# A change to a kernel

A Trainium2 kernel in raw Bass. Each change is traced through the code before it is run; then its result is given, and at the end why.

## The kernel

This version passes the check below. Parts that the changes do not touch are left out, as marked.

~~~python
from collections import namedtuple
from contextlib import ExitStack
import concourse.bass as bass
from concourse import mybir
F32 = mybir.dt.float32
F32R = mybir.dt.float32r
BF16 = mybir.dt.bfloat16
I32 = mybir.dt.int32
ALU = mybir.AluOpType
ACT = mybir.ActivationFunctionType
AX = mybir.AxisListType.X
P = 128
# ... lines 13 to 20 left out
def build(nc, x_in, ln1_w, ln1_b, wq, bq, wk, bk, wv, bv, wo, bo, ln2_w, ln2_b,
          fc_w, fc_b, proj_w, proj_b, w_switch, b_switch, w1, b1, w2, b2, out):
    B, N, D = x_in.shape
    T = B * N
    NT = T // P
    NG = NT // GROUP
    KD = D // P
# ... lines 28 to 31 left out
    E = b_switch.shape[0]
# ... lines 33 to 50 left out
    with ExitStack() as ctx:
        def sem(name):
            return ctx.enter_context(nc.semaphore(name))
        def sems(name, n):
            return [sem(f"{name}{i}") for i in range(n)]
        def tile(stack, name, shape, dt=F32):
            return stack.enter_context(nc.sbuf_tensor(name, shape, dt))
        def tiles(stack, name, n, shape, dt=F32):
            return [tile(stack, f"{name}{i}", shape, dt) for i in range(n)]
        def f32(ap):
            return ap.bitcast(F32)
        bank = [ctx.enter_context(nc.psum_tensor(f"bank{i}", [P, 512], F32)) for i in range(8)]
        ident = tile(ctx, "ident", [P, P])
        upto = tile(ctx, "upto", [P, P], BF16)
        ones_bf = tile(ctx, "ones_bf", [P, P], BF16)
        ones_two = tile(ctx, "ones_two", [P, P], F32R)
        token_id = tile(ctx, "token_id", [P, NT], I32)
        expert_i = tile(ctx, "expert_i", [P, GROUP, E], I32)
        first_wins = tile(ctx, "first_wins", [P, GROUP, E])
        switch_w = tile(ctx, "switch_w", [P, KD, E])
        switch_all = tile(ctx, "switch_all", [P, E])
        centred = tile(ctx, "centred", [P, KD, 32])
        col_rows = E * KE + KM + 4 * KD
# ... lines 74 to 82 stand in the diff
            col_src = tile(once, "col_src", [col_rows, P])
            bias_raw = tile(once, "bias_raw", [BIASES, D])
            bias_parts = tiles(once, "bias_part", 2, [BIASES, D], F32R)
            blank = tile(once, "blank", [P, SLOTS // P, 2])
        qkv_w = tiles(ctx, "qkv_w", 2, [P, KD, 3 * D], F32R)
        o_w = tiles(ctx, "o_w", 2, [P, KD, D], F32R)
        up_w = tiles(ctx, "up_w", 2, [P, KD, HID], F32R)
        down_w = tiles(ctx, "down_w", 2, [P, KM, D], F32R)
        s_pool_const = sem("pool_const")
        s_dve_const = sem("dve_const")
        s_switch = sem("switch_loaded")
        s_cols_src = sem("cols_src_loaded")
        s_bias_raw = sem("bias_raw_loaded")
# ... lines 96 to 98 left out
        s_foldq, s_folded, s_fcb = sem("ln1_b_spread"), sem("ln_biases_folded"), sem("hidden_bias_made")
        s_bias_rows = sem("bias_rows_made")
        s_blank = sem("tables_blanked")
        s_x = sems("x_loaded", GROUP + NG - 1)
        s_mean, s_centred = sem("switch_mean"), sem("switch_centred")
        s_ast, s_art = sem("a_stats"), sem("a_roots")
        s_aturn, s_axt = sem("a_turned"), sem("a_xt_made")
        s_alog, s_alge, s_alt = sem("a_logits"), sem("a_logits_out"), sem("a_logits_turned")
        s_apick, s_aseen, s_acount = sem("a_picked"), sem("a_seen"), sem("a_counted")
        s_aexp, s_adisp, s_amark = sem("a_exped"), sem("a_dispatched"), sem("a_marked")
        s_parts = sem("a_parts")
        s_aslot = sem("a_slotted")
# ... lines 111 to 116 stand in the diff
        s_blog, s_blge, s_blt = sem("b_logits"), sem("b_logits_out"), sem("b_logits_turned")
        s_bpick, s_bexp, s_bseen, s_bcount = sem("b_picked"), sem("b_exped"), sem("b_seen"), sem("b_counted")
        s_bdisp, s_bident, s_bfac, s_bmade = sem("b_dispatched"), sem("b_numbered"), sem("b_factors"), sem("b_passed")
        s_bsent, s_bstored = sems("b_sent", 2), sems("b_stored", 2)
        one = {f: sem(f"experts_{f}") for f in ("table", "token", "stat", "root", "unit", "turned", "xt", "xtl",
                                                "up", "relu", "down", "fin", "high1", "low1")}
        expert_sems = ExpertSems(
            rows=[sems(f"experts_rows{b}", ST) for b in range(3)], sent=sems("experts_sent", 4),
            got1=sems("experts_got1", PAIRS), got2=sems("experts_got2", PAIRS), **one)
        def weight_buffers(stack, name):
            raw = tile(stack, f"{name}_raw", [P, KD, EH])
            w2s = tiles(stack, f"{name}_w2", 2, [P, KE, D])
# ... lines 129 to 152 left out
        with ExitStack() as phase:
# ... lines 154 to 156 left out
            small_a = tile(phase, "ra_small", [P, 9, NT])
# ... lines 158 to 189 left out
        with ExitStack() as mid:
# ... lines 191 to 200 left out
            x1 = tiles(mid, "x1_", 8, [P, D])
            z = tiles(mid, "z_", 5, [P, D])
            zn = tile(mid, "zn_", [P, D])
# ... lines 204 to 236 left out
        s_zn = sem("zn_made")
# ... lines 238 to 272 left out
        def passed_at(s):
            g, half = divmod(s - 20, GROUP)
            first = g * GROUP + 2 * half
            return [first, first + 1] if 0 <= g and half < 2 and first < PASSED_IN_STEPS else []
# ... lines 277 to 282 left out
                                 "(s t) (h d) -> t h s d", t=8, h=HEADS)[t]).then_inc(s_kvin[i], 16)
        def issue_queries(engine, n, t):
            i, rows = n % 2, slice(n * P, (n + 1) * P)
            engine.dma_start(queries[i][t * HD:(t + 1) * HD, :, t * HEADS:(t + 1) * HEADS],
                             qkv_rows[0, rows, :].rearrange(
                                 "(s t) (d h) -> t d s h", t=8, d=HD)[t]).then_inc(s_qin[i], 16)
        def set_of(i, j):
            return 4 * j + i
        pieces = [
            (qkv_w, KD, [(wq, 0, D), (wk, D, D), (wv, 2 * D, D)]),
            (o_w, KD, [(wo, 0, D)]),
            (up_w, KD, [(fc_w, 0, HID)]),
            (down_w, KM, [(proj_w, 0, D)]),
# ... lines 296 to 306 stand in the diff
            _, n, parts = pieces[i]
            return piece_raw[i % 2][:, 0:n * (parts[-1][1] + parts[-1][2])].rearrange("p (k n) -> p k n", k=n)
        def piece_cut(i, w, k, c, given):
            cut = w[:, k, c:c + D]
            if i == 0 and c == 0:
                return cut.rearrange("p (h d) -> p d h", h=HEADS) if given else cut.rearrange("p (d h) -> p d h", d=HD)
            return cut
        block = ctx.enter_context(nc.Block())
        @block.sync
        def _(sp):
            def load_weights(x, ex, c):
                a, b = c * 2 * P, (c + 1) * 2 * P
                if x > ex.first:
# ... lines 320 to 342 left out
            sp.dma_start(switch_all[:], b_switch.unsqueeze(0).broadcast_to([P, E])).then_inc(s_switch, 16)
# ... lines 344 to 346 left out
            sp.dma_start(table.rearrange("(p c) r -> p c r", p=P), blank[:]).then_inc(s_blank, 16)
            col_parts = [(b1.rearrange("e (m p) -> (e m) p", p=P), E * KE),
                         (fc_b.rearrange("(m p) -> m p", p=P), KM)]
            col_parts += [(v.rearrange("(m p) -> m p", p=P), KD) for v in (ln1_w, ln1_b, ln2_w, ln2_b)]
            row = 0
            for src, n in col_parts:
                sp.dma_start(col_src[row:row + n, :], src).then_inc(s_cols_src, 16)
                row += n
            for i, v in enumerate((bq, bk, bv, bo, proj_b)):
                sp.dma_start(bias_raw[i:i + 1, :], v.unsqueeze(0)).then_inc(s_bias_raw, 16)
            sp.dma_start(bias_raw[5:5 + E, :], b2).then_inc(s_bias_raw, 16)
            for c in range(PAIRS):
                load_weights(0, xa, c)
            for g in range(NG):
                if g == NG - 2:
# ... lines 362 to 369 stand in the diff
            def read_table(ex):
                sp.dma_start(ex.buf.table[:], ex.slots.rearrange("(c p) r -> p c r", p=P)).then_inc(ex.sem.table, 16)
            def load_piece(i):
                view = piece_view(i)
                if i == 2:
                    sp.wait_ge(s_folded, 1)
                for w, c, n in pieces[i][2]:
                    if i >= 2:
                        sp.wait_ge(s_wlow, chunks_through(i - 2))
                    sp.dma_start(view[:, :, c:c + n], w.rearrange("(k p) n -> p k n", p=P)).then_inc(s_piece[i], 16)
            for u in range(E * PAIRS):
                x, j = divmod(u, PAIRS)
                if x + 2 < E:
                    load_weights(x + 2, xa, j)
                if u == 0:
                    sp.wait_ge(s_atab, 4)
                    load_piece(0)
                    load_piece(1)
                elif LATE <= u < LATE + len(chunks):
# ... lines 389 to 398 stand in the diff
                    sp.wait_ge(s_xr, n - 7)
                sp.dma_start(x1[n % 8][:], mid_rows[n * P:(n + 1) * P, :]).then_inc(s_x[n % 8], 16)
            def store_grids(n):
                i, rows = n % 2, slice(n * P, (n + 1) * P)
                sp.wait_ge(s_feat, n + 1)
                sp.wait_ge(s_val, n + 1)
                sp.dma_start(qkv_rows[:, rows, :].rearrange("c p d -> p c d"),
                             feats[i][:].rearrange("p (c d) -> p c d", c=3)).then_inc(s_grid[i], 16)
            def load_keys(n):
                i, rows = n % 2, slice(n * P, (n + 1) * P)
                sp.wait_ge(s_grid[i], 16 * (n // 2 + 1))
                if n == 0:
# ... lines 411 to 430 left out
            sp.wait_ge(s_wlow, len(chunks))
            sp.wait_ge(s_folded, 2)
            for n in range(2):
                load_row(n)
            for s in range(MID_STEPS):
# ... lines 436 to 445 left out
                for n in passed_at(s)[0:1]:
# ... lines 447 to 469 left out
        def _(pool):
            pool.memset(minus_half[:], -0.5).then_inc(s_pool_const, 1)
            pool.memset(ident[:], 0.0).then_inc(s_pool_const, 1)
# ... lines 473 to 475 left out
            pool.affine_select(out=ident[:], in_=ident[:], compare_op=ALU.not_equal, fill=1.0, base=0,
# ... lines 477 to 494 left out
            def pass_factors_b(g):
# ... lines 496 to 499 left out
                pool.tensor_tensor(w, entry_b[g % 2][:, :, 1], rstd_b[g % 2][:], ALU.mult).then_inc(s_bfac, 1)
                pool.wait_ge(s_bfac, 4 * g + 1)
                pool.tensor_tensor(wm, w, mv_b[g % 2][:, :, 0], ALU.mult).then_inc(s_bfac, 1)
                pool.tensor_scalar(factor, w, 1.0, None, ALU.add).then_inc(s_bfac, 1)
                pool.wait_ge(s_bfac, 4 * g + 2)
                pool.tensor_scalar(shift, wm, -1.0, None, ALU.mult).then_inc(s_bfac, 1)
            def send(n):
                g, i = divmod(n, GROUP)
                if i == 0:
                    pool.wait_ge(s_bident, g + 1)
                    pool.wait_ge(s_bdisp, 9 * (g + 1))
                pool.indirect_dma_start(
                    table, bass.IndirectOffsetOnAxis(ap=dest_b[g % 2][:, i:i + 1], axis=0),
                    entry_b[g % 2][:, i], None, bounds_check=SLOTS - 1, oob_is_err=False).then_inc(s_bsent[g % 2], 16)
# ... lines 514 to 565 left out
            def pass_factors(b):
                these = slice(b * BATCH, (b + 1) * BATCH)
                w, wm, shift, factor = (small_a[:, 5 + i, these] for i in range(4))
                pool.wait_ge(s_adisp, 11 * b + 4)
                pool.tensor_tensor(w, fields_a[:, these, 1], rstd_a[:, these], ALU.mult).then_inc(s_apass, 1)
                pool.wait_ge(s_apass, 4 * b + 1)
                pool.tensor_tensor(wm, w, mv_a[:, these, 0], ALU.mult).then_inc(s_apass, 1)
                pool.tensor_scalar(factor, w, 1.0, None, ALU.add).then_inc(s_apass, 1)
                pool.wait_ge(s_apass, 4 * b + 2)
                pool.tensor_scalar(shift, wm, -1.0, None, ALU.mult).then_inc(s_apass, 1)
            for g in range(NG):
                roots_a(g)
                if g == 2:
                    pool.memset(f32(bias_rows[:]), 0.0).then_inc(s_pool_const, 1)
# ... lines 580 to 589 left out
            def roots_z(st, n):
                pool.wait_ge(s_stz, 2 * (n + 1))
                pool.tensor_scalar(st[:, 8:9], st[:, 7:8], EPS, None, ALU.add).then_inc(s_rsz, 1)
                pool.tensor_scalar(st[:, 9:10], st[:, 7:8], 1.0 + EPS, EPS * EPS, ALU.mult, ALU.add).then_inc(s_rsz, 1)
                pool.wait_ge(s_rsz, 3 * n + 2)
                pool.tensor_tensor(st[:, 8:10], st[:, 8:10], minus_half[:, 0:2], ALU.pow).then_inc(s_rsz, 1)
            def root(st, stat, rs, n):
                pool.wait_ge(stat, 2 * (n + 1))
                pool.tensor_scalar(st[:, 7:8], st[:, 7:8], EPS, None, ALU.add).then_inc(rs, 1)
                pool.wait_ge(rs, 2 * n + 1)
                pool.tensor_tensor(st[:, 8:9], st[:, 7:8], minus_half[:, 0:1], ALU.pow).then_inc(rs, 1)
            def low_hidden(g, m):
                u = g * KM + m
                pool.wait_ge(s_hid, 2 * (u + 1))
                if u >= 3:
                    pool.wait_ge(s_down, u - 2)
                pool.tensor_tensor(hids[1][u % 3][:], hid[u % 2][:], f32(hids[0][u % 3][:]),
                                   ALU.subtract).then_inc(s_hidl, 1)
            for i in range(4):
                pool.wait_ge(xa.sem.sent[i], 16 * (E * ST // 4))
            pool.wait_ge(xa.sem.down, E * PAIRS)
            pool.wait_ge(s_wlow, len(chunks))
            pool.wait_ge(s_folded, 2)
            for s in range(MID_STEPS):
# ... lines 614 to 619 stand in the diff
                    pool.wait_ge(s_xo, n + 1)
                    if n >= 9:
                        pool.wait_ge(s_x2, n - 8)
                    pool.tensor_tensor(xr[n % 9][:], x1[n % 8][:], xo[n % 3][:], ALU.add).then_inc(s_xr, 1)
                if at(s, 0) is not None:
                    roots_z(stz[s % 3], s)
                if 0 <= g_up < NG:
                    low_hidden(g_up, 2 * j_up + 1)
                if group_at(s, 16) is not None:
# ... lines 629 to 638 stand in the diff
            pass_factors_b(NG - 1)
            for n in range((NG - 1) * GROUP, NT):
                send(n)
            for i in range(2):
                pool.wait_ge(s_bsent[i], 64 * (NG // 2))
            for i in range(2):
                pool.wait_ge(s_bstored[i], 16 * (NT // GROUP))
            for i in range(2):
                pool.wait_ge(s_x2s[i], 16 * (NG // 2))
            run_experts(xb)
        @block.scalar
        def _(act):
# ... lines 651 to 719 left out
            def pass_rows(g):
                for n in range(g * GROUP, (g + 1) * GROUP):
                    if n % BATCH == 0:
                        act.wait_ge(s_apass, 4 * (n // BATCH + 1))
                    act.activation(x_all[:, n], x_all[:, n], ACT.Identity, bias=small_a[:, 7, n:n + 1],
                                   scale=small_a[:, 8, n:n + 1]).then_inc(s_amade, 1)
# ... lines 726 to 731 left out
                if g >= 1:
                    logits_out(g - 1)
                if g == NG - 1:
                    soften_a(0)
            for c in range(PAIRS):
                high_weights(0, xa, c)
            act.wait_ge(s_cols_t, 1)
            act.copy(cols[:], bank[2][:, 0:col_rows]).then_inc(s_cols, 1)
            pass_rows(0)
            soften_a(1)
            for g in range(1, NG):
                pass_rows(g)
# ... lines 744 to 750 stand in the diff
                    else:
                        act.copy(high, given).then_inc(s_whigh, 1)
            run_experts(xa, middle_weights)
            def turn_zn(n):
                act.wait_ge(s_znt, n + 1)
                if n >= 2:
                    act.wait_ge(s_vv, n - 1)
                act.copy(xnts[0][n % 2][:], bank[B_TURN][:, 0:D].rearrange("p (k t) -> p k t", k=KD)).then_inc(s_xnh, 1)
            def turn_h(n):
                g, t = divmod(n, GROUP)
                act.wait_ge(s_hnt, n + 1)
                if t == 0 and g >= 2:
# ... lines 763 to 789 left out
            act.wait_ge(s_wlow, len(chunks))
            act.wait_ge(s_folded, 2)
# ... lines 792 to 859 left out
        def _(dve):
            def stats(n0, count):
                g = n0 // GROUP
                st, mv = stat_b[g % 2], mv_b[g % 2]
                if n0 % GROUP == 0 and g >= 2:
                    dve.wait_ge(s_bfac, 4 * (g - 1))
                for n in range(n0, n0 + count):
                    dve.wait_ge(s_x2, n + 1)
                    dve.bn_stats(st[:, n % GROUP], x2[:, n % (2 * GROUP)]).then_inc(s_bstat, 1)
                for n in range(n0, n0 + count):
                    dve.wait_ge(s_bstat, 2 * n0 + n - n0 + 1)
                    dve.bn_aggr(mv[:, n % GROUP], st[:, n % GROUP]).then_inc(s_bstat, 1)
            def choose(g, src):
# ... lines 873 to 876 left out
                dve.tensor_tensor(lg_b[:], src, rstd_b[g % 2][:].unsqueeze(2).broadcast_to(wide), ALU.mult).then_inc(s_bpick, 1)
                dve.wait_ge(s_bpick, step + 1)
                dve.tensor_tensor(lg_b[:], lg_b[:], switch_all[:].unsqueeze(1).broadcast_to(wide), ALU.add).then_inc(s_bpick, 1)
# ... lines 880 to 884 left out
                dve.tensor_tensor(sub_b[g % 2][:], lg_b[:], best[:, 0].unsqueeze(2).broadcast_to(wide), ALU.subtract).then_inc(s_bpick, 1)
                dve.wait_ge(s_bpick, step + 4)
                dve.scalar_tensor_tensor(out=mask_b[:], in0=sub_b[g % 2][:], scalar=0.0, in1=first_wins[:], op0=ALU.is_ge,
                                         op1=ALU.mult).then_inc(s_bpick, 1)
# ... lines 889 to 891 left out
                dve.tensor_tensor(hot_b[g % 2][:], first_wins[:], best[:, 1].unsqueeze(2).broadcast_to(wide),
# ... lines 893 to 902 left out
            def read_counts(g, src):
# ... lines 904 to 906 left out
                dve.tensor_tensor(cnt_b[:], src, hot_b[g % 2][:], ALU.mult).then_inc(s_bdisp, 1)
            def dispatch(g):
# ... lines 909 to 916 left out
                dve.tensor_scalar(sm[:, 1], sm[:, 0], float(CAP), float(NOWHERE), ALU.is_gt, ALU.mult).then_inc(s_bdisp, 1)
                dve.scalar_tensor_tensor(out=sm[:, 2], in0=best[:, 1], scalar=float(-CAP), in1=sm[:, 0],
                                         op0=ALU.mult, op1=ALU.add).then_inc(s_bdisp, 1)
# ... lines 920 to 928 left out
                dve.scalar_tensor_tensor(out=entry[:, :, 1], in0=sm[:, 4], scalar=0.5, in1=sm[:, 5],
                                         op0=ALU.mult, op1=ALU.mult).then_inc(s_bdisp, 1)
            def passed(n):
# ... lines 932 to 936 left out
                dve.tensor_scalar(pass_b[:, n % GROUP], x2[:, n % (2 * GROUP)], fac_b[g % 2][:, 3, i:i + 1],
                                  fac_b[g % 2][:, 2, i:i + 1], ALU.mult, ALU.add).then_inc(s_bmade, 1)
            def low_weights(x, ex, c):
# ... lines 940 to 942 left out
                dve.tensor_tensor(low[cut], ex.raw[cut], f32(high[cut]), ALU.subtract).then_inc(ex.sem.low1, 1)
            def norm_rows(x, ex, meanwhile=None):
                buf, unit = ex.buf.rows[x % 3], ex.buf.unit[x % 2]
                st, mv, rs = ex.buf.stat[x % 2], ex.buf.mean_var[x % 2], ex.buf.rstd[x % 2]
                for s in range(ST):
                    dve.wait_ge(ex.sem.rows[x % 3][s], 16 * (x // 3 + 1))
                    dve.bn_stats(st[:, s], buf[:, s]).then_inc(ex.sem.stat, 1)
                    if s == 0 and meanwhile:
                        meanwhile(0, PAIRS // 2)
                for s in range(ST):
                    dve.wait_ge(ex.sem.stat, 2 * ST * x + s + 1)
                    dve.bn_aggr(mv[:, s], st[:, s]).then_inc(ex.sem.stat, 1)
                for s in range(ST):
# ... lines 956 to 959 left out
                    dve.tensor_scalar(unit[:, s], buf[:, s], mv[:, s, 0:1], rs[:, s:s + 1], ALU.subtract,
                                      ALU.mult).then_inc(ex.sem.unit, 1)
                if meanwhile:
                    meanwhile(PAIRS // 2, PAIRS)
            def low_rows(x, ex):
                hi, lo = ex.buf.xts[x % 2]
                dve.wait_ge(ex.sem.xt, x + 1)
                dve.tensor_tensor(lo[:], bank[4][:].rearrange("p (k c) -> p k c", k=KD), f32(hi[:]),
                                  ALU.subtract).then_inc(ex.sem.xtl, 1)
            def finish(x, ex):
                dst, buf = bank[2 + x % 2], ex.buf.rows[x % 3]
                for s in range(ST):
# ... lines 972 to 976 left out
                    dve.scalar_tensor_tensor(out=ex.buf.fin[c % 4][:], in0=dst[:, s * D:(s + 1) * D],
                                             scalar=ex.buf.scale[:, c - ex.first * ST], in1=buf[:, s], op0=ALU.mult,
                                             op1=ALU.add).then_inc(ex.sem.fin, 1)
            def run_experts(ex, between=None, meanwhile=None):
                if ex.slots is None:
                    dve.wait_ge(s_atab, 3)
# ... lines 983 to 985 left out
                if ex.slots is None:
                    dve.tensor_reduce(scale_a, found[:, :, 2:PARTS], AX, ALU.add).then_inc(s_atab, 1)
                    middle_biases()
                    dve.wait_ge(s_atab, 4)
# ... lines 990 to 1022 left out
            def choose_a(b):
                these, step = slice(b * BATCH, (b + 1) * BATCH), 7 * b
                src = bank[5 - 2 * b][:].rearrange("p (t e) -> p t e", t=BATCH)[:, :, 0:E]
                wins = first_wins[:, 0:1].broadcast_to(wide)
                best, first = small_a[:, 0, these], small_a[:, 1, these]
                dve.wait_ge(s_alt, 4 * b + 4)
                dve.wait_ge(s_art, 8 * b + 8)
                dve.tensor_tensor(lg_a[:, these], src, rstd_a[:, these].unsqueeze(2).broadcast_to(wide),
                                  ALU.mult).then_inc(s_apick, 1)
                dve.wait_ge(s_apick, step + 1)
                dve.tensor_tensor(lgb_a[:, these], lg_a[:, these], switch_all[:].unsqueeze(1).broadcast_to(wide),
# ... lines 1034 to 1037 left out
                dve.tensor_tensor(sub_a[:, these], lgb_a[:, these], best.unsqueeze(2).broadcast_to(wide),
                                  ALU.subtract).then_inc(s_apick, 1)
                dve.wait_ge(s_apick, step + 4)
                dve.scalar_tensor_tensor(out=mask_a[:, these], in0=sub_a[:, these], scalar=0.0, in1=wins, op0=ALU.is_ge,
                                         op1=ALU.mult).then_inc(s_apick, 1)
# ... lines 1043 to 1045 left out
                dve.tensor_tensor(hot_a[:, these], wins, first.unsqueeze(2).broadcast_to(wide),
# ... lines 1047 to 1053 left out
            def factors_a(b):
                these, step = slice(b * BATCH, (b + 1) * BATCH), 11 * b
                total, top, root = (small_a[:, i, these] for i in (3, 4, 0))
# ... lines 1057 to 1063 left out
                dve.scalar_tensor_tensor(out=fields_a[:, these, 1], in0=top, scalar=0.5, in1=root, op0=ALU.mult,
                                         op1=ALU.mult).then_inc(s_adisp, 1)
# ... lines 1066 to 1068 left out
                dve.tensor_tensor(rest_a[:, these], fields_a[:, these, 1], parts_a[:, these, 2],
                                  ALU.subtract).then_inc(s_adisp, 1)
# ... lines 1071 to 1073 left out
                dve.tensor_tensor(parts_a[:, these, 4], rest_a[:, these], parts_a[:, these, 3],
                                  ALU.subtract).then_inc(s_adisp, 1)
# ... lines 1076 to 1079 left out
                dve.tensor_tensor(left_a[:, these], hot_a[:, these].unsqueeze(3).broadcast_to(parts),
                                  parts_a[:, these].unsqueeze(2).broadcast_to(parts), ALU.mult).then_inc(s_adisp, 1)
            def marks_a(b):
                these, step = slice(b * BATCH, (b + 1) * BATCH), 11 * b
                pos = small_a[:, 2, these]
                dve.wait_ge(s_acount, b + 1)
                dve.tensor_tensor(cnt_a[:, these], bank[6][:, 0:BATCH * E].rearrange("p (t e) -> p t e", t=BATCH),
                                  hot_a[:, these], ALU.mult).then_inc(s_adisp, 1)
# ... lines 1088 to 1090 left out
                for n in range(b * BATCH, (b + 1) * BATCH):
                    if n >= MARKS:
                        dve.wait_ge(s_aslot, n - MARKS + 1)
                    dve.tensor_scalar(mark_a[n % MARKS][:], place[:], small_a[:, 2, n:n + 1], None,
                                      ALU.is_equal).then_inc(s_amark, 1)
            def middle_biases():
# ... lines 1097 to 1099 left out
                high_q, low_q = (part[0:1, :].rearrange("o (d h) -> o d h", d=HD) for part in bias_parts)
                dve.tensor_copy(high[:], bias_raw[:]).then_inc(s_bias_split, 1)
                dve.wait_ge(s_bias_split, 1)
                dve.tensor_tensor(low[:], bias_raw[:], f32(high[:]), ALU.subtract).then_inc(s_bias_split, 1)
# ... lines 1104 to 1106 left out
                dve.tensor_tensor(low_q, by_dim, f32(high_q), ALU.subtract).then_inc(s_bias_split, 1)
                dve.tensor_copy(bias_q[:], bias_raw[0:3, :]).then_inc(s_bias_split, 1)
            for g in range(NG):
                stats_a(g)
                if g == 0:
                    dve.wait_ge(s_mean, 1)
                    dve.tensor_tensor(centred[:, :, 0:E], switch_w[:], bank[7][:, 0:E].unsqueeze(1).broadcast_to([P, KD, E]),
                                      ALU.subtract).then_inc(s_centred, 1)
# ... lines 1115 to 1122 left out
                    dve.tensor_tensor(parts_a[:, :, 1], fields_a[:, :, 0], parts_a[:, :, 0], ALU.subtract).then_inc(s_parts, 1)
# ... lines 1124 to 1132 left out
            dve.tensor_reduce(number_a[:], found[:, :, 0:2], AX, ALU.add).then_inc(s_atab, 1)
            dve.wait_ge(s_atab, 1)
            dve.tensor_scalar(empty_a[:], number_a[:], 0.0, float(NOWHERE + 1), ALU.is_equal, ALU.mult).then_inc(s_atab, 1)
            dve.wait_ge(s_atab, 2)
            dve.scalar_tensor_tensor(out=slot_a, in0=number_a[:], scalar=-1.0, in1=empty_a[:], op0=ALU.add,
                                     op1=ALU.add).then_inc(s_atab, 1)
            def middle_weights(u):
                if LATE <= u < LATE + len(chunks):
                    i, k, c = chunks[u - LATE]
                    view, (high, low) = piece_view(i), pieces[i][0]
                    dve.wait_ge(s_whigh, u - LATE + 1)
                    high, low = (piece_cut(i, w, k, c, False) for w in (high, low))
                    if i in LN_OF:
                        dve.scalar_tensor_tensor(out=low, in0=piece_cut(i, view, k, c, True), scalar=ln_column(LN_OF[i], k),
# ... lines 1147 to 1156 stand in the diff
                    by_dim = bias_q[0:1, :].rearrange("o (h d) -> o d h", h=HEADS)
                    high, low = bias_q_parts
                    high_q, low_q = (part[0:1, :].rearrange("o (d h) -> o d h", d=HD) for part in bias_q_parts)
                    dve.wait_ge(s_folded, 1)
                    dve.tensor_tensor(bias_q[:], bank[5][0:3, 0:D], bias_q[:], ALU.add).then_inc(s_bias_split, 1)
                    dve.wait_ge(s_bias_split, 6)
                    dve.tensor_copy(high[:], bias_q[:]).then_inc(s_bias_split, 1)
                    dve.wait_ge(s_bias_split, 7)
                    dve.tensor_tensor(low[:], bias_q[:], f32(high[:]), ALU.subtract).then_inc(s_bias_split, 1)
                    dve.wait_ge(s_bias_split, 8)
                    dve.tensor_copy(high_q, by_dim).then_inc(s_bias_split, 1)
                    dve.wait_ge(s_bias_split, 9)
                    dve.tensor_tensor(low_q, by_dim, f32(high_q), ALU.subtract).then_inc(s_bias_split, 1)
# ... lines 1170 to 1173 left out
            def low_o(n):
                dve.wait_ge(s_o, n + 1)
                dve.tensor_tensor(ots[1][n % 2][:], bank[B_KV][:, 0:D], f32(ots[0][n % 2][:]), ALU.subtract).then_inc(s_ol, 1)
            def attended(n):
# ... lines 1178 to 1187 left out
                dve.tensor_tensor(on[n % 2][:].rearrange("p (h e) -> p h e", e=HD), att[:, :, 0:HD],
                                  den[n % 2][:, 1].unsqueeze(2).broadcast_to([P, HEADS, HD]), ALU.mult).then_inc(s_att, 1)
            def low_zn(n):
                dve.wait_ge(s_xnh, n + 1)
                dve.tensor_tensor(xnts[1][n % 2][:], bank[B_TURN][:, 0:D].rearrange("p (k t) -> p k t", k=KD),
                                  f32(xnts[0][n % 2][:]), ALU.subtract).then_inc(s_xnl, 1)
            def low_h(n):
                g, t = divmod(n, GROUP)
                dve.wait_ge(s_hnh, n + 1)
                dve.tensor_tensor(hnts[1][g % 2][:, :, t * P:(t + 1) * P],
                                  bank[B_TURN][:, 0:D].rearrange("p (k t) -> p k t", k=KD),
                                  f32(hnts[0][g % 2][:, :, t * P:(t + 1) * P]), ALU.subtract).then_inc(s_hnl, 1)
            def aggregate(st, stat, n):
                dve.wait_ge(stat, 2 * n + 1)
                dve.bn_aggr(st[:, 6:8], st[:, 0:6]).then_inc(stat, 1)
            def add_rest(g):
                for t in range(GROUP):
                    n = g * GROUP + t
                    if t == 0:
                        dve.wait_ge(s_down, (g + 1) * KM)
                    dve.wait_ge(s_xr, n + 1)
                    if n >= 2 * GROUP:
                        dve.wait_ge(s_bmade, n - 2 * GROUP + 1)
                        dve.wait_ge(s_bturn, n - 2 * GROUP + 1)
                        dve.wait_ge(s_x2s[g % 2], 16 * (g // 2))
                    dve.tensor_tensor(x2[:, n % (2 * GROUP)], bank[B_DOWN + t // 2][:, (t % 2) * D:(t % 2 + 1) * D],
                                      xr[n % 9][:], ALU.add).then_inc(s_x2, 1)
            dve.wait_ge(s_folded, 2)
            for i in range(4):
# ... lines 1217 to 1222 stand in the diff
                    dve.tensor_tensor(cols[:, C_FCB:C_FCB + KM], bank[B_DOWN][:, 0:KM], cols[:, C_FCB:C_FCB + KM],
                                      ALU.add).then_inc(s_fcb, 1)
                if n2 is not None:
                    low_zn(n2)
                if routed(s, 2) is not None:
                    read_counts(routed(s, 2), bank[B_KV])
                if n1 is not None:
                    st = stz[n1 % 3]
                    dve.wait_ge(s_rsz, 3 * (n1 + 1))
                    dve.tensor_scalar(z[n1 % 5][:], x1[n1 % 8][:], st[:, 6:7], st[:, 8:9], ALU.subtract,
                                      ALU.mult).then_inc(s_z, 1)
                if n5 is not None:
                    low_o(n5)
# ... lines 1236 to 1242 stand in the diff
                    if g is not None:
                        stats(g * GROUP + 2 * half, 2)
                if routed(s, 1) is not None:
                    choose(routed(s, 1), bank[B_V])
                if routed(s, 2) is not None:
                    dispatch(routed(s, 2))
                    count(routed(s, 2))
                for n in passed_at(s):
                    passed(n)
                if n2 is not None:
                    dve.wait_ge(s_soft, 2 * (n2 + 1))
                    soft = feats[n2 % 2][:, 0:2 * D]
# ... lines 1255 to 1272 left out
                if at(s, 0) is not None:
                    dve.wait_ge(s_x[s % 8], 16 * (s // 8 + 2))
                    dve.bn_stats(stz[s % 3][:, 0:6], x1[s % 8][:]).then_inc(s_stz, 1)
                    aggregate(stz[s % 3], s_stz, s)
                if n5 is not None:
                    st = sth[n5 % 3]
# ... lines 1279 to 1281 left out
                    dve.tensor_scalar(hn[:], xo[n5 % 3][:], st[:, 6:7], st[:, 8:9], ALU.subtract,
                                      ALU.mult).then_inc(s_hn, 1)
# ... lines 1284 to 1305 left out
        def _(pe):
            def mm(dst, left, right, start=False, stop=False):
                return pe.matmul(dst, left, right, start=start, stop=stop, skip_group_check=True)
            def product(dst, left, right, first, last):
                (lh, ll), (rh, rl) = left, right
                mm(dst, lh, rh, start=first)
                mm(dst, lh, rl)
                return mm(dst, ll, rh, stop=last)
            def add_bias(dst, rows, first):
                mm(dst, ones_two[:, 0:P], rows, start=first)
            def turn(dst, src, start=True, stop=True):
                return pe.matmul(dst, src, ident[:], is_transpose=True, start=start, stop=stop, skip_group_check=True)
# ... lines 1318 to 1322 left out
            def logits(g, dst):
                pe.wait_ge(s_bfeat, (g + 1) * GROUP)
                for k in range(KD):
                    for i in range(GROUP):
                        last = mm(dst[32 * i:32 * i + 32, 0:P], centred[:, k], feat[i][:, k], k == 0, k == KD - 1)
# ... lines 1328 to 1331 left out
            def count(g, dst):
# ... lines 1333 to 1335 left out
                mm(dst, upto[:], hot[:], start=True)
                for j in range(GROUP - 1):
                    mm(dst[:, j + 1:], ones_bf[:], hot[:, j:j + 1].broadcast_to([P, GROUP - 1 - j, E]))
                pe.wait_ge(s_bseen, 2 * g + 1)
                mm(dst, ones_bf[:], seen_sum[:, g % 2:g % 2 + 1].broadcast_to([P, GROUP, E]), stop=True).then_inc(s_bcount, 1)
# ... lines 1341 to 1362 left out
                        last = product(dst[:, i * CAP:(i + 1) * CAP],
                                       (hi[:, k, m * P:(m + 1) * P], lo[:, k, m * P:(m + 1) * P]),
                                       (xh[:, k], xl[:, k]), k == 0, k == KD - 1)
                last.then_inc(ex.sem.up, 1)
            def down(x, j, ex):
                u = x * PAIRS + j
                dst = bank[2 + x % 2]
                h, w = ex.buf.h[u % 4], ex.w2s[x % 2]
                if j == 0:
                    if x >= ex.first + 2:
                        pe.wait_ge(ex.sem.fin, ST * (x - 1))
                    if x == 0:
                        pe.wait_ge(s_bias_rows, 32)
# ... lines 1376 to 1382 stand in the diff
                    m = 2 * j + i
                    for s in range(ST):
                        last = mm(dst[:, s * D:(s + 1) * D], h[:, i, s * P:(s + 1) * P], w[:, m], stop=m == KE - 1)
                last.then_inc(ex.sem.down, 1)
            def run_experts(ex, between=None):
                turn_rows(ex.first, ex)
                for u in range(ex.first * PAIRS, ex.end * PAIRS + 2):
                    x, j = divmod(u, PAIRS)
                    if x < ex.end:
                        up(x, j, ex)
                        if j == 2 and x + 1 < ex.end:
                            turn_rows(x + 1, ex)
                    if u >= ex.first * PAIRS + 2:
# ... lines 1396 to 1407 left out
            def logits_a(g):
# ... lines 1409 to 1413 left out
                for k in range(KD):
                    for i in range(GROUP):
                        last = mm(bank[4][32 * i:32 * i + 32, 0:P], centred[:, k], xt_a[(g * GROUP + i) % 8][:, k],
# ... lines 1417 to 1421 left out
            def count_a(b):
# ... lines 1423 to 1427 left out
                mm(dst, upto[:], hot_a[:, b0:b0 + BATCH], start=True)
                for j in range(BATCH - 1):
                    mm(dst[:, j + 1:], ones_bf[:], hot_a[:, b0 + j:b0 + j + 1].broadcast_to([P, BATCH - 1 - j, E]))
                mm(dst, ones_bf[:], seen_a[:, b:b + 1].broadcast_to([P, BATCH, E]), stop=True).then_inc(s_acount, 1)
            def slot_tokens(b):
                sums = bank[7][:, 0:E * ST * PARTS].rearrange("p (e s f) -> p s e f", s=ST, f=PARTS)
                pe.wait_ge(s_adisp, 11 * b + 9)
                for n in range(b * BATCH, (b + 1) * BATCH):
                    pe.wait_ge(s_amark, n + 1)
                    for s in range(ST):
                        last = mm(sums[:, s], mark_a[n % MARKS][:, s * P:(s + 1) * P], left_a[:, n], n == 0 and s == 0,
# ... lines 1439 to 1441 left out
            for g in range(NG + 2):
# ... lines 1443 to 1445 left out
                if g == 0:
# ... lines 1447 to 1449 left out
                    for k in range(KD):
                        last = mm(bank[7][:, 0:E], mean_mat[:], switch_w[:, k], k == 0, k == KD - 1)
                    last.then_inc(s_mean, 1)
                if 1 <= g <= NG:
                    logits_a(g - 1)
                if g >= 2:
                    turn_logits(g - 2)
                if g == NG:
                    count_a(0)
            pe.wait_ge(s_cols_src, 16 * 6)
            pe.matmul(bank[2][:, 0:col_rows], col_src[:], ident[0:col_rows, 0:col_rows], is_transpose=True,
                      start=True, stop=True).then_inc(s_cols_t, 1)
            slot_tokens(0)
            count_a(1)
            slot_tokens(1)
            def fold_ln1(u):
# ... lines 1466 to 1471 stand in the diff
                                      i == k == 0, i == 2 and k == KD - 1)
                    last.then_inc(s_folded, 1)
            run_experts(xa, fold_ln1)
            pe.wait_ge(s_piece[2], 16)
            for m in range(KM):
                for k in range(KD):
                    last = mm(bank[B_DOWN][:, m:m + 1], piece_view(2)[:, k, m * P:(m + 1) * P], ln_column(3, k),
                              m == k == 0, m == KM - 1 and k == KD - 1)
            last.then_inc(s_folded, 1)
            def sum_kv(n):
                pe.wait_ge(s_kvin[n % 2], 16 * 9 * (n // 2 + 1))
                if n >= 1:
                    pe.wait_ge(s_att, 4 * n - 3)
                for i in range(4):
                    for j in range(4):
                        last = mm(bank[B_ATT][32 * j:32 * j + 32, i * P:(i + 1) * P], values[n % 2][:, set_of(i, j)],
# ... lines 1488 to 1494 left out
            def sum_att(n):
                pe.wait_ge(s_kv, n + 1)
                pe.wait_ge(s_qin[n % 2], 16 * 8 * (n // 2 + 1))
                for i in range(4):
                    for j in range(4):
                        last = mm(bank[B_ATT][32 * j:32 * j + 32, i * P:(i + 1) * P], kv[:, i, 32 * j:32 * j + 32],
# ... lines 1501 to 1523 left out
            def down_mid(g, m):
# ... lines 1525 to 1527 left out
                for t in range(GROUP):
                    dst = bank[B_DOWN + t // 2][:, (t % 2) * D:(t % 2 + 1) * D]
                    if m == 0:
                        add_bias(dst, bias_rows[:, PB:PB + D], t % 2 == 0)
# ... lines 1532 to 1536 left out
            def project(n):
                dst = bank[B_V][:, 0:D]
                pe.wait_ge(s_ol, n + 1)
                add_bias(dst, bias_rows[:, BO:BO + D], True)
                for k in range(KD):
                    last = product(dst, (ots[0][n % 2][:, k * P:(k + 1) * P], ots[1][n % 2][:, k * P:(k + 1) * P]),
                                   (o_w[0][:, k], o_w[1][:, k]), False, k == KD - 1)
                last.then_inc(s_wo, 1)
            def qkv(n, v_free):
                hi, lo = xnts[0][n % 2], xnts[1][n % 2]
                pe.wait_ge(s_xnl, n + 1)
                for b, c0, w, done in ((B_QK, 0, 2 * D, s_qk), (B_V, 2 * D, D, s_vv)):
                    dst = bank[b][:, 0:w]
                    if b == B_QK and n >= 1:
# ... lines 1551 to 1560 stand in the diff
            pe.wait_ge(s_bias_rows, 64)
            pe.wait_ge(s_wlow, len(chunks))
            turn_free = None
            v_free = None
            kv_free = None
            for s in range(MID_STEPS):
                g_up, j_up = divmod(s - 10, GROUP)
                g_down, j_down = divmod(s - 11, GROUP)
# ... lines 1569 to 1575 stand in the diff
                        last = turn(dst[:, k * P:(k + 1) * P], zn[:, k * P:(k + 1) * P])
                    last.then_inc(s_znt, 1)
                    turn_free = (s_xnl, n + 1)
                if 0 <= g_up < NG:
                    up_mid(g_up, 2 * j_up)
                g = routed(s, 0)
                if g is not None:
                    pe.wait_ge(*v_free)
                    logits(g, bank[B_V])
                    v_free = (s_blge, g + 1)
                if at(s, 4) is not None:
                    sum_kv(s - 4)
# ... lines 1588 to 1674 left out
~~~

## The check

Each version is built for the chip and then run in the instruction-level simulator with its race detector on. The run must end, and the outputs must be finite and agree with the reference within bounds. A version can fail by a data race, a semaphore race, a deadlock, NaN or inf, wrong values, a read of memory that it has not written, or a refusal by the build. The simulator fills memory that was never written with NaN and refuses most reads of bytes that still belong to an earlier tile.

## Change 1, to the kernel above

~~~diff
--- before.py
+++ after.py
@@ -74,9 +74,9 @@
         cols = tile(ctx, "cols", [P, col_rows])
         C_FCB = E * KE
         C_LN = C_FCB + KM
-        BO, PB = 3 * D, 4 * D
-        BIASES = 5 + E
-        bias_rows = tile(ctx, "bias_rows", [P, BIASES * D], F32R)
+        BO, PB = 0, D
+        PROJ, BIASES = 3, 5 + E
+        bias_rows = tile(ctx, "bias_rows", [P, (BIASES - PROJ) * D], F32R)
         seen_sum = tile(ctx, "seen_sum", [P, 2, E], BF16)
         minus_half = tile(ctx, "minus_half", [P, GROUP])
         with ExitStack() as once:
@@ -111,6 +111,7 @@
         s_atab, s_apass, s_amade, s_astored = (
             sem("a_slots_made"), sem("a_pass_factors"), sem("a_passed"), sem("a_stored"))
         s_piece = sems("piece_loaded", 4)
+        s_shift, s_shifted = sem("last_row_spread"), sem("qkv_rows_shifted")
         s_whigh = sem("middle_high_made")
         s_wlow = sem("middle_low_made")
         s_bstat, s_broot, s_bturn, s_bfeat = sem("b_stats"), sem("b_roots"), sem("b_turned"), sem("b_features")
@@ -296,11 +297,14 @@
         ]
         chunks = [(i, k, c) for i, (_, n, parts) in enumerate(pieces) for k in range(n)
                   for c in range(0, parts[-1][1] + parts[-1][2], D)]
-        LATE = 4
-        LN_OF = {0: 0, 2: 2}
+        LATE = 6
+        LN_OF = {2: 2}
         def ln_column(i, k):
             return cols[:, C_LN + i * KD + k:C_LN + i * KD + k + 1]
-        FOLD = 5
+        FOLD = 4
+        SHIFTED = 3 * KD
+        last_row = small_a[:, 0:4].rearrange("p a t -> p (a t)")
+        shift_of = [bank[6][:, 0:D], bank[6][:, D:2 * D], bank[7][:, 0:D]]
         def chunks_through(i):
             return sum(c[0] <= i for c in chunks)
         def piece_view(i):
@@ -362,8 +366,8 @@
                     sp.wait_ge(s_bias_split, 5)
                     sp.wait_ge(s_pool_const, 12)
                     for i, part in enumerate(bias_parts):
-                        sp.dma_start(f32(bias_rows[i:i + 1, :]).rearrange("o (b d) -> o b d", b=BIASES),
-                                     f32(part[:])).then_inc(s_bias_rows, 16)
+                        sp.dma_start(f32(bias_rows[i:i + 1, :]).rearrange("o (b d) -> o b d", b=BIASES - PROJ),
+                                     f32(part[PROJ:BIASES, :])).then_inc(s_bias_rows, 16)
                     for c in range(PAIRS):
                         load_weights(1, xa, c)
                 store_quad(g)
@@ -389,10 +393,11 @@
                     i = chunks[u - LATE][0]
                     if i + 2 < len(pieces) and chunks[u - LATE + 1][0] != i:
                         load_piece(i + 2)
-                if u == FOLD + 4:
+                if u == LATE + SHIFTED:
                     sp.wait_ge(s_bias_split, 10)
+                    sp.wait_ge(s_wlow, SHIFTED)
                     for i, part in enumerate(bias_q_parts):
-                        sp.dma_start(f32(bias_rows[i:i + 1, 0:3 * D]).rearrange("o (b d) -> o b d", b=3),
+                        sp.dma_start(f32(qkv_w[i][P - 1:P, KD - 1, :]).rearrange("o (b d) -> o b d", b=3),
                                      f32(part[:])).then_inc(s_bias_rows, 16)
             def load_row(n):
                 if n >= 8:
@@ -614,6 +619,10 @@
                 g_up, j_up = divmod(s - 10, GROUP)
                 if 0 <= g_up < NG:
                     low_hidden(g_up, 2 * j_up)
+                if s == 20:
+                    pool.wait_ge(s_blank, 16)
+                for n in passed_at(s):
+                    send(n)
                 if at(s, 5) is not None:
                     root(sth[(s - 5) % 3], s_sth, s_rsh, s - 5)
                     n = s - 5
@@ -629,10 +638,6 @@
                     roots_b(group_at(s, 16))
                 if routed(s, 2) is not None:
                     pass_factors_b(routed(s, 2))
-                if s == 20:
-                    pool.wait_ge(s_blank, 16)
-                for n in passed_at(s):
-                    send(n)
             roots_b(NG - 1)
             for n in range(PASSED_IN_STEPS, (NG - 1) * GROUP):
                 send(n)
@@ -744,7 +749,10 @@
             def middle_weights(u):
                 if LATE <= u < LATE + len(chunks):
                     i, k, c = chunks[u - LATE]
-                    act.wait_ge(s_piece[i], 16 * len(pieces[i][2]))
+                    if u < LATE + SHIFTED:
+                        act.wait_ge(s_shifted, u - LATE + 1)
+                    else:
+                        act.wait_ge(s_piece[i], 16 * len(pieces[i][2]))
                     high, given = piece_cut(i, pieces[i][0][0], k, c, False), piece_cut(i, piece_view(i), k, c, True)
                     if i in LN_OF:
                         act.activation(high, given, ACT.Identity, scale=ln_column(LN_OF[i], k)).then_inc(s_whigh, 1)
@@ -1147,10 +1155,18 @@
                                                  in1=f32(high), op0=ALU.mult, op1=ALU.subtract).then_inc(s_wlow, 1)
                     else:
                         dve.tensor_tensor(low, piece_cut(i, view, k, c, True), f32(high), ALU.subtract).then_inc(s_wlow, 1)
+                if 0 <= u - LATE + 1 < SHIFTED:
+                    i, k, c = chunks[u - LATE + 1]
+                    row = piece_view(i)[:, k, c:c + D]
+                    dve.wait_ge(s_folded, 1)
+                    dve.scalar_tensor_tensor(out=row, in0=row, scalar=ln_column(0, k), in1=shift_of[c // D],
+                                             op0=ALU.mult, op1=ALU.subtract).then_inc(s_shifted, 1)
                 if u == 0:
                     dve.memset(fold_q[:], 0.0).then_inc(s_foldq, 1)
                     dve.wait_ge(s_foldq, 1)
                     dve.wait_ge(s_cols, 1)
+                    dve.tensor_scalar(last_row, ident[:, P - 1:P].broadcast_to([P, P]), ln_column(0, KD - 1), None,
+                                      ALU.mult).then_inc(s_shift, 1)
                     for i in range(3):
                         dve.tensor_copy(fold_q[:, i, :, i], cols[:, C_LN + KD:C_LN + 2 * KD]).then_inc(s_foldq, 1)
                 if u == FOLD + 2:
@@ -1217,6 +1233,7 @@
                 dve.wait_ge(xa.sem.sent[i], 16 * (E * ST // 4))
             dve.wait_ge(xa.sem.down, E * PAIRS)
             dve.memset(seen_sum[:, 0], 0.0).then_inc(s_bseen, 1)
+            dve.memset(zn[:, D - 1:D], 1.0).then_inc(s_zn, 1)
             for s in range(MID_STEPS):
                 n1, n2, n4, n5 = (at(s, k) for k in (1, 2, 4, 5))
                 if s == 5:
@@ -1236,7 +1253,7 @@
                 if n1 is not None:
                     if n1 >= 1:
                         dve.wait_ge(s_znt, n1)
-                    dve.tensor_scalar(zn[:], x1[n1 % 8][:], st[:, 6:7], st[:, 9:10], ALU.subtract,
+                    dve.tensor_scalar(zn[:, 0:D - 1], x1[n1 % 8][:, 0:D - 1], st[:, 6:7], st[:, 9:10], ALU.subtract,
                                       ALU.mult).then_inc(s_zn, 1)
                 for half in range(2):
                     g = group_at(s, 15 + half)
@@ -1376,7 +1393,7 @@
                         pe.wait_ge(s_pool_const, 12)
                         pe.wait_ge(s_dve_const, 6)
                     for s in range(ST):
-                        add_bias(dst[:, s * D:(s + 1) * D], bias_rows[:, (5 + x - ex.first) * D:(6 + x - ex.first) * D], s == 0)
+                        add_bias(dst[:, s * D:(s + 1) * D], bias_rows[:, (2 + x - ex.first) * D:(3 + x - ex.first) * D], s == 0)
                 pe.wait_ge(ex.sem.relu, 2 * (u + 1))
                 pe.wait_ge(ex.sem.got2[j], 16 * (x + 1))
                 for i in range(2):
@@ -1466,6 +1483,10 @@
                 if u == FOLD:
                     pe.wait_ge(s_foldq, 4)
                     pe.wait_ge(s_piece[0], 16 * 3)
+                    pe.wait_ge(s_shift, 1)
+                    pe.wait_ge(s_atab, 5)
+                    mm(bank[6][:, 0:2 * D], last_row, piece_view(0)[:, KD - 1, 0:2 * D], True, True)
+                    mm(bank[7][:, 0:D], last_row, piece_view(0)[:, KD - 1, 2 * D:3 * D], True, True)
                     for i in range(3):
                         for k in range(KD):
                             last = mm(bank[5][0:3, 0:D], fold_q[:, i, k], piece_view(0)[:, k, i * D:(i + 1) * D],
@@ -1551,10 +1572,9 @@
                         pe.wait_ge(s_feat, n)
                     if b == B_V and v_free:
                         pe.wait_ge(*v_free)
-                    add_bias(dst, bias_rows[:, c0:c0 + w], True)
                     for k in range(KD):
                         last = product(dst, (hi[:, k], lo[:, k]),
-                                       (qkv_w[0][:, k, c0:c0 + w], qkv_w[1][:, k, c0:c0 + w]), False, k == KD - 1)
+                                       (qkv_w[0][:, k, c0:c0 + w], qkv_w[1][:, k, c0:c0 + w]), k == 0, k == KD - 1)
                     last.then_inc(done, 1)
             for i in range(4):
                 pe.wait_ge(xa.sem.sent[i], 16 * (E * ST // 4))
@@ -1569,7 +1589,7 @@
                 n = at(s, 2)
                 if n is not None:
                     dst = bank[B_TURN]
-                    pe.wait_ge(s_zn, n + 1)
+                    pe.wait_ge(s_zn, n + 2)
                     if turn_free:
                         pe.wait_ge(*turn_free)
                     for k in range(KD):
~~~

### Trace

1. The hunks, in order.
- Constants: BO, PB become 0 and D; `PROJ = 3`; `bias_rows` loses three D-wide blocks.
- New semaphores `s_shift`, `s_shifted`.
- LATE 4 to 6, `LN_OF` loses piece 0, FOLD 5 to 4; `SHIFTED`, `last_row` over `small_a[:, 0:4]`, `shift_of` in banks 6 and 7.
- sync: the bias DMA takes rows PROJ..BIASES; the q/k/v bias DMA now targets `qkv_w[i][P-1:P, KD-1, :]`.
- gpsimd: `send` moves earlier in a step.
- scalar: the first six chunks wait on `s_shifted`.
- vector: in-place shift of piece 0, production of `last_row`, memset of `zn[:, D-1:D]`, `zn` written over 0:D-1.
- tensor: expert bias index 5 becomes 2; two matmuls into banks 6 and 7; `qkv` drops `add_bias`; `s_zn` wait n+2.

2. Sizes. `bank[6][:, D:2 * D]` fits 512 columns at D = 256, so KD = 2. `last_row` must be [P, P] to match the broadcast of `ident`, so 4·NT = 128 and NT = 32. Piece 0 has 2·3 = 6 chunks, and `SHIFTED = 3 * KD` = 6. These agree.

3. Bias blocks. `bias_raw` holds bq, bk, bv, bo, proj_b, then b2 from row 5. `part[PROJ:BIASES, :]` starts at bo, so bo is block 0, proj_b block 1 and b2 starts at block 2. BO = 0, PB = D and `(2 + x - ex.first) * D` match. Source rows BIASES-3 equal the destination's b. SBUF shrinks by 3 KiB per partition.

4. Is the algebra the same? A normalised row sums to zero, so its last entry is minus the sum of the others. Then the row times W equals the sum over j < 255 of zn_j(ln_j W_j − ln_last W_last). `last_row[k, m]` is `ident[k, 127]` times the ln1 weight of feature 255, so the matmul gives `ln_last * W_last` on every partition. The vector op computes `row * ln_column(0, k) - shift`. Row 127 of k = 1 becomes zero up to rounding and is then replaced by the bias, with zn's last column 1. The high part of 1.0 is 1 and its low part 0, so `product` adds bias high plus bias low. The q bias was written in (d h) order by `high_q`/`low_q`, the order of `qkv_w`. Since `fold_q` is multiplied with the raw piece, the ln1_b term is intact. Same values up to rounding.

5. `last_row`: who else uses `small_a[:, 0:4]`? Printed users are `choose_a` (0, 1), `factors_a` (0, 3, 4), and `marks_a` (2), all before run_experts. `pass_factors` and `pass_rows` use 5 to 8. The marks fed `slot_tokens`, whose sums give `found`, whose reduction precedes `wait_ge(s_atab, 4)`. The reads are therefore complete before u = 0. `ident` comes through `s_cols`: the scalar copy follows `s_cols_t`, and that transpose read `ident`. The `cols` read follows the same wait. Closed by `dve.wait_ge(s_cols, 1)`.

6. Can the new tensor waits be met? `s_shift` is raised by vector at u = 0, `s_foldq` reaches 1 + 3 = 4. For `s_atab, 5`, printed increments are number_a, empty_a, slot_a and scale_a, four in all. A fifth must stand in the omitted lines just after `dve.wait_ge(s_atab, 4)`, lines 990 to 1022, or in 983 to 985. That wait guards a vector reader of `scale_a`, a plausible place for it. Those lines are not printed; no deadlock can be asserted.

7. Banks 6 and 7. Last earlier readers: `cnt_a` reads bank 6 before the marks; `found` comes from bank 7's sums, consumed by increment 4 at the latest. Printed expert use is bank 2 + x % 2, bank 4 and bank 5; the banks of `up` are left out. Each new matmul has start and stop, at most 512 fp32 columns, one bank. The increment sits on the last matmul of bank 5, and the Trainium skill's TensorE page states matmuls complete in program order, so `s_folded` covers both. The vector reader waits for it and has only one PSUM input, as the PSUM page requires.

8. Does the tighter spacing deadlock? Vector at u = 5 waits `s_folded` 1, raised by tensor at u = 4. Tensor there has issued up(4) and down(2). down(2) needs relu(2), and up(4) needs expert 1's transposed rows and weights. Work of vector's trip 5 that concerns up(5) is not needed before the fold, though the bodies are partly left out. Scalar at u = 6 waits `s_shifted` 1, made by vector at u = 5. Vector at u = 6 waits `s_whigh` 1, then shifts chunk 1; scalar at u = 7 waits 2. At u = 10 chunk 5 is shifted, and at u = 11 it is cut. The `s_shifted` and `s_folded` waits always point to an earlier trip, and vector's `s_whigh` wait to scalar's same trip.

9. Is the raw piece mutated too early? The fold reads it before `s_folded`; vector writes only after it. `load_piece(2)` reuses the buffer at sync's u = 11, after `s_wlow` 6, which follows all six shifts and both cuts. Closed by `chunks_through(0)` = 6.

10. Bias row DMA. At u = LATE + 6 = 12, sync waits `s_bias_split` 10 and `s_wlow` 6. Each low cut followed its high cut through `s_whigh`, so both tensors' row 127 is complete. The two DMAs bring `s_bias_rows` to 64; tensor waits 64 before the middle. Expert bias uses only 32, and cannot be met by the later pair ahead of time because sync's u = 12 depends on `s_wlow`, which follows down(0).

11. The late chunks. Piece sizes look like 6, 2, 8 and 8 chunks (KM = 8 from two per step over four steps), ending at u = 29. With eight experts of four pairs the loop has 32 trips; E and PAIRS are not printed, but 30 trips fit that reading.

12. `zn`. The memset takes `s_zn` to 1, and row n takes it to n + 2; tensor waits n + 2. For n = 0 that is 2: ones column and 255 columns both done. Later rows never touch column 255. The memset follows `s_folded` 2, the sent waits and `xa.sem.down`, the same waits that guarded vector's first `zn` write.

13. `qkv`: `start=first` at k == 0 falls on the first matmul of each bank, and five more accumulate. The removed `add_bias` held the start flag before; none is lost.

14. The moved `send`. Pool at s = 20 sends token tiles 0 and 1 before `root` and `roots_z(20)`. It waits `s_bident` and nine `s_bdisp` of group 0. Could these depend on pool's later work in this step? Vector's step 20 before dispatch needs `s_rsz` 3·20, made by pool at step 19. The `hn` write that needs this step's `root` comes after dispatch and `passed`. `low_hidden(2 * j_up)` still precedes. Even a dispatch in the same step is reachable; no cycle is seen.

15. Weighing. No printed line yields a fault. The residual risks are the fifth `s_atab` increment and the banks of `up`, both out of sight. The riskiest new access is the in-place shift of piece 0 against the fold that reads it, closed by `dve.wait_ge(s_folded, 1)`. The forecast is a pass.

Verdict before the run: it passes the check (chance of passing: 80 in 100).

### Result

The version deadlocked.

~~~text
DeadlockException: Deadlock detected!
simulate(): machine quiescent with 49 timeline(s) still parked — deadlock:
  core 0 I-1270: parked on SemWait { wait: SyncWait { sync_type: semaphore, id: 183, ant_name: Some("experts_fin"), wait_mode: sem_ge_imm, wait_value: Some(1), wait_reg: None }, receive_overhead_ns: 8 }
  core 0 I-139: parked on SemWait { wait: SyncWait { sync_type: semaphore, id: 182, ant_name: Some("experts_down"), wait_mode: sem_ge_imm, wait_value: Some(4), wait_reg: None }, receive_overhead_ns: 0 }
  core 0 I-2542: parked on SemWait { wait: SyncWait { sync_type: semaphore, id: 180, ant_name: Some("experts_up"), wait_mode: sem_ge_imm, wait_value: Some(6), wait_reg: None }, receive_overhead_ns: 4 }
  core 0 I-4533: parked on SemWait { wait: SyncWait { sync_type: semaphore, id: 182, ant_name: Some("experts_down"), wait_mode: sem_ge_imm, wait_value: Some(4), wait_reg: None }, receive_overhead_ns: 7 }
[cut]
~~~

## Trying a fix

The cut message shows four of 49 parked timelines. `experts_up` is below 6 and `experts_down` below 4. The `down` wait fits vector's `finish(0)`, and gpsimd's `experts_fin` wait then fits its row send. Tensor's own line is cut. It issues `up(4)`, `down(2)`, then very likely `fold_ln1(4)`, so a stop there leaves `up` at 5 and `down` at 3. The added suspect in that fold is `pe.wait_ge(s_atab, 5)`: the printed increments are `number_a`, `empty_a`, `slot_a` and `scale_a`, four in all. That no left-out line raises a fifth is likely, not shown. The repair must only order the new bank 7 write after both reductions of `found`. Count 4 does that, and lowering this wait beats adding an increment that orders nothing.

~~~diff
--- before.py
+++ after.py
@@ -1485,5 +1485,5 @@
                     pe.wait_ge(s_piece[0], 16 * 3)
                     pe.wait_ge(s_shift, 1)
-                    pe.wait_ge(s_atab, 5)
+                    pe.wait_ge(s_atab, 4)
                     mm(bank[6][:, 0:2 * D], last_row, piece_view(0)[:, KD - 1, 0:2 * D], True, True)
                     mm(bank[7][:, 0:D], last_row, piece_view(0)[:, KD - 1, 2 * D:3 * D], True, True)
~~~

Sync already waits for `s_atab` 4, so tensor can meet that count, and increment 4 follows the last printed read of `found`. `s_shift` and `s_foldq` come from vector's trip 0. The remaining risk is that `FOLD = 4` puts the fold before `down(3)`: if sync holds piece 0 back until `experts_down` reaches 4, the same deadlock stays. The left-out body of `load_weights` decides that. Chance of passing: 57 in 100.

The patched version passed the check.

The pass confirms that the wait for 5 was the stop and that `FOLD = 4` can stay. It does not tell a missing fifth increment from one raised only behind this wait, and the patched version was not run on a chip. The patch cures the fault and gives up nothing of the change: both new matmuls still follow the reductions of `found`. That no fifth increment stands in left-out lines was a guess, marked likely.

## Why change 1 failed

The rule that decides the case comes from the code and the message: a threshold must be reachable without the instructions behind the wait. Before the change the fold did not wait on `s_atab` and wrote only bank 5, so it needed no guard on bank 7. Count 4 is raised by the last printed reduction of `found`.

A chip would hang as well (not run); the Trainium skill's page on debugging hangs lists unsatisfiable semaphore waits as a usual cause.

The trace in hindsight. Step 6 went wrong. It counted four increments, then wrote "A fifth must stand in the omitted lines" and called the place plausible. The increment was inferred from the wait that needed it. The printed code pointed the other way: the diff adds a new wait for 5 and no increment, while the printed waits `sp.wait_ge(s_atab, 4)` and `dve.wait_ge(s_atab, 4)` ask for 4 at most.

Step 8 then found no cycle because it took `s_folded` 1 as raised at trip 4, without carrying that open wait forward. Step 15 named the fifth increment as a residual risk, yet said "No printed line yields a fault"; four printed increments against a wait for five was the warning. The bank 7 and `dve.wait_ge(s_folded, 1)` arguments hold once the fold runs, and the patched version keeps those lines.

To carry over. When a change adds a wait on a semaphore or raises its threshold, list the increments that can fire without the instructions behind that wait and compare the total with the threshold. Do not infer a missing increment from the wait that needs it.
